# A change to a kernel

A Trainium2 kernel in raw Bass. Each change is traced through the code before it is run; then its result is given, and at the end why.

## The inputs

From the reference program:

~~~python
kernel_name = 'mk_vit_tower_d1_tok_img256_r4_248e32'
~~~

The reference program's inputs, by name, type and shape:

~~~text
x: float32 [32, 64, 64, 64]
L0_tok_ln_q_w: float32 [64]
L0_tok_ln_q_b: float32 [64]
L0_tok_Wq: float32 [64, 64]
L0_tok_ln_kv_w: float32 [64]
L0_tok_ln_kv_b: float32 [64]
L0_tok_Wkv: float32 [128, 64]
L0_tok_proj_w: float32 [64, 64]
L0_tok_proj_b: float32 [64]
L0_attn_Wx: float32 [64, 128]
L0_attn_bx: float32 [128]
L0_attn_Wbc: float32 [64, 256]
L0_attn_bbc: float32 [256]
L0_attn_Wd: float32 [64, 128]
L0_attn_bd: float32 [128]
L0_attn_Wy: float32 [128, 64]
L0_attn_by: float32 [64]
L0_ffn_w1s: float32 [255, 64]
L0_ffn_b1s: float32 [255]
L0_ffn_w2s: float32 [255, 64, 64]
L0_ffn_b2s: float32 [255, 64]
~~~

## The kernel

This version passes the check below. Parts that the changes do not touch are left out, as marked.

~~~python
import numpy as np
import concourse.bass as bass
from concourse import mybir
from contextlib import ExitStack
F32 = mybir.dt.float32
F32R = mybir.dt.float32r
ALU = mybir.AluOpType
ACT = mybir.ActivationFunctionType
AX = mybir.AxisListType
P = 128
B, C, HW = 32, 64, 64
S = 4
TH = HW // S
TOK = TH * TH
NP = S * S
HEADS = 8
HD = C // HEADS
PIX = HW * HW
TILES = B // 2
CH = 512
# ... lines 21 to 27 stand in the diff
        return ctx.enter_context(nc.psum_tensor(name, [P, CH], F32))
# ... lines 29 to 36 stand in the diff
    va = sb("va", [P, NCH, CH])
    half_px = sb("half_px", [P, TH, 2, HW])
# ... lines 39 to 43 left out
    msq = sb("msq", [P, CH])
    rkv = sb("rkv", [P, CH])
# ... lines 46 to 60 left out
    sel = sb("sel", [P, 2, 32])
    msel = sb("msel", [P, 2, 32])
# ... lines 63 to 70 stand in the diff
    LOADS, CENTRED, MASKS = 16 * 6, 8, 32
    with ExitStack() as wctx:
        wsem = lambda n: wctx.enter_context(nc.semaphore(n))
        zeroed, loaded, masks, scaled, prod, folded = (wsem(n) for n in
            ("w_zeroed", "w_loaded", "w_masks", "w_scaled", "w_prod", "w_folded"))
        with nc.Block(no_gpsimd_drain=True) as block:
            @block.sync
            def _(sp):
                for b in range(2):
                    sp.dma_start(vec[C * b:C * b + C, 0:5], A["tok_vectors"]).then_inc(loaded, 16)
                sp.dma_start(x[:, 0, :], x_v[0, :, :]).then_inc(x_in[0], 16)
                sp.wait_ge(zeroed, 2)
                for b in range(2):
# ... lines 84 to 86 left out
                    sp.dma_start(w_ld[s, :, s], w).then_inc(loaded, 16)
                    sp.dma_start(w_out[o, s], w[:, 3, :]).then_inc(loaded, 16)
# ... lines 89 to 92 left out
            def _(pool):
                g = nc.gpsimd
                n = [0]
                def step(ins):
                    ins.then_inc(masks, 1)
                    n[0] += 1
                    pool.wait_ge(masks, n[0])
                def band(view, fill_outside, lo_base, lo_pat, lo_mul, hi_base, hi_pat, hi_mul):
                    step(g.affine_select(out=view, in_=view, compare_op=ALU.is_ge, fill=fill_outside, base=lo_base,
                                         pattern=lo_pat, channel_multiplier=lo_mul))
                    step(g.affine_select(out=view, in_=view, compare_op=ALU.is_ge, fill=fill_outside, base=hi_base,
                                         pattern=hi_pat, channel_multiplier=hi_mul))
# ... lines 105 to 109 left out
                step(g.affine_select(out=cen[:, :], in_=cen[:, :], compare_op=ALU.not_equal, fill=1.0, base=0,
                                     pattern=[[-1, P]], channel_multiplier=1))
# ... lines 112 to 148 left out
            def _(pe):
# ... lines 150 to 154 left out
                nc.tensor.matmul(b_k[1][:, 1:2], w_ld[:, 2, :], vec[:, 3:4], start=True, stop=True).then_inc(prod, 1)
                pe.wait_ge(folded, 6)
                nc.tensor.matmul(b_v[0][:, 0:1], w_ld[:, 3, :], vec[:, 6:7], start=True, stop=True).then_inc(prod, 1)
    names = (
        "px_halved px_quartered pooled pooled_squared pooled_biased q_moments q_mean_sq q_var q_ln q_rstd q_product "
        "q_scaled q_ready squared moments square_sums kv_mean_sq kv_var kv_clamped kv_ln kv_rstd kv_product v_copied "
        "qk_ready scores scores_scaled scores_max scores_shifted exps exp_sum exp_recip exps_scaled weights "
        "a_spread va_ready halved quartered paired folded attn_out h1_ready")
    done = {n: sem(n) for n in names.split()}
    block = ctx.enter_context(nc.Block(no_gpsimd_drain=True))
    def live(t):
        return 0 <= t < TILES
# ... lines 167 to 172 stand in the diff
            sp.wait_ge(done["kv_product"], NCH * (t - NX + 1))
            sp.wait_ge(done["moments"], t - NX + 1)
# ... lines 175 to 180 stand in the diff
        def square(t, part):
            if not live(t):
                return
            if part == 0:
                act.wait_ge(x_in[t % NX], 16 * (t // NX + 1))
                if t > 0:
                    act.wait_ge(done["square_sums"], t)
            a.activation(x_sq[:, 2 * part:2 * part + 2, :], x[:, t % NX, 1024 * part:1024 * part + 1024].rearrange("p (j n) -> p j n", n=CH),
                         ACT.Square).then_inc(done["squared"], 1)
        def pool_square(t):
# ... lines 191 to 195 left out
            a.activation(rs2[:, TOK:2 * TOK], rs2[:, 0:TOK], ACT.Square, scale=NP ** -0.5).then_inc(done["pooled_squared"], 1)
# ... lines 197 to 262 left out
        for t in range(TILES + 2):
# ... lines 264 to 281 left out
            square(t, 1)
            copy_v(t - 1, 5)
# ... lines 284 to 289 stand in the diff
        H2 = TH // 2
        def halve(t, h):
            if not live(t):
                return
            pool.wait_ge(x_in[t % NX], 16 * (t // NX + 1))
            v = x[:, t % NX, :].rearrange("p (h s w) -> p h s w", s=S, w=HW)
            s = slice(H2 * h, H2 * h + H2)
            if t > 0:
                pool.wait_ge(done["px_quartered"], 2 * (t - 1) + h + 1)
            g.tensor_tensor(half_px[:, s, :, :], v[:, s, 0:2, :], v[:, s, 2:4, :], ALU.add).then_inc(done["px_halved"], 1)
        def quarter(t, h):
# ... lines 301 to 303 left out
            pool.wait_ge(done["px_halved"], 2 * t + h + 1)
            if t > 0:
                pool.wait_ge(done["pooled"], t)
            g.tensor_tensor(quarter_px[:, s, :], half_px[:, s, 0, :], half_px[:, s, 1, :], ALU.add).then_inc(done["px_quartered"], 1)
# ... lines 308 to 316 left out
        def fold_row(t, e):
# ... lines 318 to 324 left out
            g.tensor_tensor(dst, p1[:, :, :, 0, :], p1[:, :, :, 1, :], ALU.add).then_inc(done["quartered"], 1)
        def fold_pairs(t):
# ... lines 327 to 332 left out
            g.tensor_tensor(pre3[:, :, :], p2[:, :, 0:2], p2[:, :, 2:4], ALU.add).then_inc(done["paired"], 1)
        def fold_last(t):
            if not live(t):
                return
            pool.wait_ge(done["paired"], t + 1)
# ... lines 338 to 344 stand in the diff
            quarter(t, 0)
            halve(t, 1)
# ... lines 347 to 351 left out
    @block.vector
    def _(v):
        d = nc.vector
        def slot(n):
# ... lines 356 to 431 left out
        def weigh(t):
# ... lines 433 to 438 left out
            for h in range(2):
                d.tensor_tensor(hs(a_sb, h), hs(b_s, h), hb(rc, h), ALU.mult).then_inc(done["weights"], 1)
        def q_var(t):
# ... lines 442 to 444 left out
            d.scalar_tensor_tensor(rq[:, :], rq[:, :], -1.0, b_x[:, TOK:2 * TOK], ALU.mult, ALU.add).then_inc(done["q_var"], 1)
        def q_scale(t):
# ... lines 447 to 452 left out
            d.tensor_tensor(qs[:, :], b_x[:, 0:TOK], rq[:, :], ALU.mult).then_inc(done["q_scaled"], 1)
        def finish(t):
            if not live(t):
                return
            v.wait_ge(done["attn_out"], t + 1)
# ... lines 458 to 472 stand in the diff
            va_mul(t - 3, 4)
# ... lines 474 to 479 stand in the diff
            scale_exps(t - 2)
            va_mul(t - 3, 6)
# ... lines 482 to 485 left out
            va_mul(t - 3, 7)
# ... lines 487 to 492 stand in the diff
        def kv(t, n):
# ... lines 494 to 496 left out
            if n == 0:
                pe.wait_ge(x_in[t % NX], 16 * (t // NX + 1))
            m = NCH * t + n
            if m > 1:
                pe.wait_ge(done["qk_ready"], m - 1)
                pe.wait_ge(done["v_copied"], m - 1)
# ... lines 503 to 505 left out
            mm(b_k[i][HI, :], w_kv[HI, 0, HI], px(t, j, HI), start=True, stop=True).then_inc(done["kv_product"], 1)
# ... lines 507 to 547 left out
        def q_moments(t):
# ... lines 549 to 553 left out
            mm(b_x[:, :], avg_px[:, :], rs2[:, :], start=True, stop=True).then_inc(done["q_moments"], 1)
        def q_mm(t):
# ... lines 556 to 558 left out
            mm(b_x[:, 0:TOK], gq[:, :], rs2[:, 0:TOK], start=True, stop=True).then_inc(done["q_product"], 1)
        def out_mm(t):
# ... lines 561 to 563 left out
            if t + 3 < TILES:
                pe.wait_ge(done["kv_mean_sq"], t + 4)
            else:
# ... lines 567 to 584 stand in the diff
            spread(t - 2, 1)
            kv(t, 0)
            scores(t - 1, 1)
            q_mm(t)
# ... lines 589 to 600 stand in the diff
BLK = 128
TOKENS = B * TOK
NBLK = (TOKENS + GRP * (BLK - 1)) // BLK
NBLK += -NBLK % 8
X0, P0, H0, ID0 = 0, 64, 76, 140
KT = 7
# ... lines 607 to 635 stand in the diff
    right, left = (sb(n, [P, QC]) for n in ("right", "left"))
    grp = sb("grp", [P, QC])
    group_no, region = sb("group_no", [P, GRP]), sb("region", [P, GRP])
    hot = sb("hot", [P, QC + 1, GRP], BF16)
    tri, one = sb("tri", [P, P], BF16), sb("one", [P, P], BF16)
    base = sb("base", [P, 2, GRP])
    rank, slot, slot_i = sb("rank", [P, QC, GRP]), sb("slot", [P, QC]), sb("slot_i", [P, 2, QC], I32)
    fill = sb("fill", [P, ROW])
    iop, ones = sb("iop", [P, 1]), sb("ones", [P, GRP])
    count, blocks, block_end, ended, steps_on = (sb(n, [P, GRP]) for n in ("count", "blocks", "block_end", "ended", "steps_on"))
    blocks_i, lead, lead_on = sb("blocks_i", [P, GRP], I32), sb("lead", [P, GRP + 1]), sb("lead_on", [P, GRP])
    block_group, block_row, block_lead = (sb(n, [P, 1]) for n in ("block_group", "block_row", "block_lead"))
# ... lines 648 to 683 stand in the diff
            sp.dma_start(dst, src).then_inc(table, 16)
            n += 16
        sp.wait_ge(consts, CONST_ALL)
        spare = rows_d[SPARE * BLK:SPARE * BLK + BLK, :]
        sp.dma_start(spare, fill[:, :]).then_inc(filled, 16)
        w2 = A["w2T"]
# ... lines 690 to 714 left out
        sp.wait_ge(filled, 16)
        heads = rows_d[0:SPARE * BLK, :].rearrange("(g r) c -> g (r c)", g=GRP)
        pads = spare[0:BLK - 1, :].rearrange("(o r) c -> o (r c)", o=1)
        sp.dma_start(heads[:, 0:(BLK - 1) * ROW], pads.broadcast_to([GRP, (BLK - 1) * ROW])).then_inc(filled, 16)
        sp.wait_ge(filled, 32)
        table_loads[0] = n
    @block.gpsimd
    def _(pool):
        g = nc.gpsimd
        n = [0]
        def step(ins):
            ins.then_inc(consts, 1)
            n[0] += 1
# ... lines 728 to 736 stand in the diff
        step(g.iota(base[:, 0, :], pattern=[[REG * BLK, GRP]], base=BLK - 1, channel_multiplier=0, allow_small_or_imprecise_dtypes=True))
        step(g.memset(tri[:, :], 1.0))
        step(g.affine_select(out=tri[:, :], in_=tri[:, :], compare_op=ALU.is_ge, fill=0.0, base=-1, pattern=[[1, P]], channel_multiplier=-1))
        step(g.memset(one[:, :], 1.0))
        step(g.memset(ones[:, :], 1.0))
        step(g.iota(iop[:, :], pattern=[[0, 1]], base=0, channel_multiplier=1, allow_small_or_imprecise_dtypes=True))
        step(g.memset(fill[:, :], 0.0))
        step(g.iota(fill[:, ID0:ID0 + 1].bitcast(I32), pattern=[[0, 1]], base=TOKENS, channel_multiplier=0))
        step(g.memset(wt[:, :, 6, :], 0.0))
        v = wt[:, :, 6, :]
        step(g.affine_select(out=v, in_=v, compare_op=ALU.not_equal, fill=1.0, base=-(H0 - 16), pattern=[[0, GRP], [-1, C]], channel_multiplier=1))
# ... lines 748 to 750 left out
        def done(ins):
            ins.then_inc(weights, 1)
# ... lines 753 to 775 left out
        def scatter(c):
# ... lines 777 to 781 left out
            for k in range(QC):
                g.indirect_dma_start(rows_d, bass.IndirectOffsetOnAxis(ap=slot_i[:, c % 2, k:k + 1], axis=0), pay[:, c % 2, k, :], None).then_inc(scattered[c % 2], 16)
        for c in range(CHN):
            path_weights(c)
            scatter(c)
# ... lines 787 to 798 stand in the diff
            i = 2 * c + k
            act.wait_ge(centred2, i + 1)
            if i > 0:
                act.wait_ge(var2, i)
            a.activation(sq2[:, :], b_l2[:, 0:TOK], ACT.Square).then_inc(squared2, 1)
        def log_var2(c, k):
# ... lines 805 to 807 left out
            act.wait_ge(var2, i + 1)
            if i > 0:
                act.wait_ge(norm2, i)
            a.activation(r2[:, :], b_l2[:, TOK:2 * TOK], ACT.Ln, bias=eps[:, :]).then_inc(ln2, 1)
        def recip_std2(c, k):
            if not live(c):
                return
            act.wait_ge(ln2, 2 * c + k + 1)
# ... lines 816 to 889 left out
        def keep_x(c, k):
# ... lines 891 to 893 left out
            if c > 1:
                act.wait_ge(scattered[c % 2], 16 * QC * (c // 2))
            a.activation(turned_rows(c, k, X0), b_t[:, 0:TOK].rearrange("p (f b c) -> p f b c", f=2, b=2), ACT.Copy).then_inc(x_kept, 1)
        def keep_logits(c, k, b):
            if not live(c):
                return
            act.wait_ge(logits, 2 * c + k + 1)
# ... lines 901 to 903 left out
            a.activation(lg[:, c % 2, n:n + 2, :], b_g[:, b, :].rearrange("p (f n) -> p f n", f=2), ACT.Copy).then_inc(logits_kept, 1)
        def path_mags(c):
# ... lines 906 to 909 left out
            if c > 1:
                act.wait_ge(scattered[c % 2], 16 * QC * (c // 2))
# ... lines 912 to 918 stand in the diff
            delta_exp(t - 2, 1)
            recip_std2(t - 1, 0)
# ... lines 921 to 946 left out
            square2(t, 0)
            log_var3(t - 2, 1)
# ... lines 949 to 978 stand in the diff
                return
            i = 2 * c + k
            v.wait_ge(rstd2, i + 1)
            if i > 1:
                v.wait_ge(proj_c, i - 1)
                v.wait_ge(proj_d, i - 1)
            d.tensor_tensor(xn2[:, i % 2, :], b_l2[:, 0:TOK], r2[:, :], ALU.mult).then_inc(norm2, 1)
        def gate(c, k):
            if not live(c):
                return
            i = 2 * c + k
            v.wait_ge(proj_bx, i + 1)
            v.wait_ge(one_minus, i + 1)
            d.scalar_tensor_tensor(two(om[:, i % 2, :]), b_p2[:, :, 0:TOK], b_p[:, 1:2], two(om[:, i % 2, :]), ALU.add, ALU.mult).then_inc(gated, 1)
# ... lines 993 to 1047 left out
        def one_hot(c):
# ... lines 1049 to 1057 left out
            d.tensor_tensor(hot[:, 0:QC, :], grp[:, :].rearrange("p (n o) -> p n o", o=1).broadcast_to([P, QC, GRP]),
                            group_no[:, :].rearrange("p (o g) -> p o g", o=1).broadcast_to([P, QC, GRP]), ALU.is_equal).then_inc(hot_ready, 1)
        def slots(c):
# ... lines 1061 to 1064 left out
            d.tensor_tensor(rank[:, :, :], b_t[:, 0:QC * GRP].rearrange("p (n g) -> p n g", g=GRP),
                            base[:, q, :].rearrange("p (o g) -> p o g", o=1).broadcast_to([P, QC, GRP]), ALU.add).then_inc(ranks_used, 1)
            d.tensor_tensor(base[:, 1 - q, :], b_t[:, QC * GRP:(QC + 1) * GRP], base[:, q, :], ALU.add).then_inc(ranks_used, 1)
            v.wait_ge(ranks_used, 2 * c + 2)
            d.tensor_tensor(rank[:, :, :], rank[:, :, :], hot[:, 0:QC, :], ALU.mult).then_inc(rank_hot, 1)
            v.wait_ge(rank_hot, c + 1)
            if c > 1:
                v.wait_ge(scattered[c % 2], 16 * QC * (c // 2))
# ... lines 1073 to 1079 stand in the diff
            normalise3(t - 2, 0)
            choose_rest(t - 3)
            normalise2(t - 1, 1)
            gate(t - 1, 0)
# ... lines 1084 to 1093 left out
        def step(ins):
            ins.then_inc(steps, 1)
            n[0] += 1
            v.wait_ge(steps, n[0])
        total = base[:, CHN % 2, :]
# ... lines 1099 to 1123 left out
    def _(pe):
        mm = nc.tensor.matmul
# ... lines 1126 to 1132 left out
        def spread2(c, k):
            if not live(c):
                return
            pe.wait_ge(squared2, 2 * c + k + 1)
            mm(b_l2[:, TOK:2 * TOK], avg[:, :], sq2[:, :], start=True, stop=True).then_inc(var2, 1)
        def project_bx(c, k):
            if not live(c):
                return
            i = 2 * c + k
            pe.wait_ge(norm2, i + 1)
            if i > 0:
                pe.wait_ge(h2_ready, i)
            for at, kind in ((0, 1), (TOK, 0)):
                for b in range(2):
                    j = mm(b_p2[:, b, at:at + TOK], w_p[half(b), kind, :], xn2[half(b), i % 2, :], start=True, stop=True)
            j.then_inc(proj_bx, 1)
        def project_c(c, k):
# ... lines 1150 to 1152 left out
            pe.wait_ge(driven, i + 1)
            for b in range(2):
                j = mm(b_p2[:, b, 0:TOK], w_p[half(b), 2, :], xn2[half(b), i % 2, :], start=True, stop=True)
            j.then_inc(proj_c, 1)
        def project_d(c, k):
# ... lines 1158 to 1166 stand in the diff
            for b in range(2):
                j = mm(b_d[:, TOK * b:TOK * b + TOK], w_d[:, b, :], xn2[:, i % 2, :], start=True, stop=True)
            j.then_inc(proj_d, 1)
        def project_y(c, k):
            if not live(c):
                return
            pe.wait_ge(gated_y, 2 * c + k + 1)
            if 2 * c + k == 0:
                pe.wait_ge(consts, CONST_LN)
            i = 2 * c + k
            for b in range(2):
                mm(b_p2[half(b), 0, TOK:2 * TOK], w_y[:, :], y[:, TOK * b:TOK * b + TOK], start=True, stop=False)
            mm(b_p2[:, 0, TOK:2 * TOK], ident[:, :], h1[:, TOK * i:TOK * i + TOK], start=False, stop=True).then_inc(y_out, 1)
# ... lines 1180 to 1202 left out
        def centre3(c, k):
            if not live(c):
                return
            i = 2 * c + k
            pe.wait_ge(h2_ready, i + 1)
            if i > 0:
                pe.wait_ge(norm3, i)
            mm(b_l3[:, 0:TOK], cen[:, :], h2[:, i % 2, :], start=True, stop=True).then_inc(centred3, 1)
# ... lines 1211 to 1215 left out
        def score(c, k):
# ... lines 1217 to 1222 left out
            else:
                pe.wait_ge(parts, 10)
                pe.wait_ge(consts, CONST_ROUTE)
# ... lines 1226 to 1230 left out
            j.then_inc(logits, 1)
        def ranks(c):
# ... lines 1233 to 1237 left out
            n = (QC + 1) * GRP
            mm(b_t[:, 0:n], tri[:, :], flat, start=True, stop=False)
# ... lines 1240 to 1246 stand in the diff
            project_c(t - 2, 1)
            spread2(t - 1, 1)
            turn_x(t - 3, 1)
            project_y(t - 2, 1)
            score(t - 2, 0)
            centre3(t - 2, 1)
            project_bx(t - 1, 0)
# ... lines 1254 to 1267 left out
        for at, col in ((0, block_group), (P, block_row), (2 * P, block_lead)):
# ... lines 1269 to 1271 left out
def mix_blocks(nc, ctx, block, routed, wt, gid, row0, ident, rows_d, out_d):
    def sb(name, shape, dt=F32):
        return ctx.enter_context(nc.sbuf_tensor(name, shape, dt))
    def sem(name):
        return ctx.enter_context(nc.semaphore(name))
# ... lines 1277 to 1292 left out
    tables_ready, scattered, table, logits_kept, table_loads = routed
# ... lines 1294 to 1297 left out
    def steps_of(eng, step, skew, ahead=0):
# ... lines 1299 to 1326 left out
        def step(k, j):
            m = TURN * k + j
            for h in range(2):
                if there(m):
                    b, i = 2 * m + h, 2 * j + h
                    v.wait_ge(weighed, m + 1)
                    if due(b - RING + 1):
                        v.wait_ge(turned_a, b - RING + 1)
                        v.wait_ge(turned_b, b - RING + 1)
                    d.tensor_tensor(xs[:, i % RING, :, :], rows[:, i, X0:X0 + C].rearrange("p (o c) -> p o c", o=1).broadcast_to([P, UNITS, C]),
                                    rows[:, i, P0:P0 + UNITS].rearrange("p (u o) -> p u o", o=1).broadcast_to([P, UNITS, C]), ALU.mult).then_inc(scaled, 1)
                if there(m - 1):
                    b, i = 2 * m - 2 + h, (2 * j - 2 + h) % ROWS
                    v.wait_ge(turned_b, b + 1)
                    if due(m - 2):
                        v.wait_ge(mixed, m - 2)
                    d.tensor_copy(xsT[:, i % RING, 4:KT, :], turned[h][1][:, 0:3 * P].rearrange("p (u n) -> p u n", u=3)).then_inc(kept_b, 1)
            if there(m - 2):
                v.wait_ge(mixed, m - 1)
                if due(m - 3):
                    v.wait_ge(back, m - 3)
                d.tensor_copy(oT[:, j % 2, :], ob[j % 2][:, 0:P]).then_inc(mixed_kept, 1)
# ... lines 1349 to 1355 left out
        def step(k, j):
            m = TURN * k + j
            if there(m + 1):
                n = (j + 1) % TURN
                q = k if j + 1 < TURN else k + 1
                for i in (2 * n, 2 * n + 1):
                    act.wait_ge(rows_in[i], 16 * (q + 1))
                a.activation(rows[:, 2 * n:2 * n + 2, P0:P0 + UNITS], rows[:, 2 * n:2 * n + 2, P0:P0 + UNITS], ACT.Gelu).then_inc(weighed, 1)
            for h in range(2):
                if there(m):
                    b, i = 2 * m + h, 2 * j + h
                    g = act.value_load(gid[0:1, b:b + 1] if isinstance(b, int) else gid[0:1, bass.ds(b, 1)], min_val=0, max_val=GRP - 1)
                    if due(m - 1):
                        act.wait_ge(mixed, m - 1)
                    a.activation(w_cur[:, i % RING, :, :], wt[:, bass.ds(g, 1), :, :].rearrange("p o k c -> p (o k) c"), ACT.Copy).then_inc(w_kept, 1)
                    act.wait_ge(turned_a, b + 1)
                    a.activation(xsT[:, i % RING, 0:4, :], turned[h][0][:, :].rearrange("p (u n) -> p u n", u=4), ACT.Copy).then_inc(kept_a, 1)
            if there(m - 2):
                i = (2 * j - 4) % ROWS
                act.wait_ge(back, m - 1)
                q = k if j >= 2 else k - 1
                if due(q):
                    act.wait_ge(written[i], 16 * q)
                    act.wait_ge(written[i + 1], 16 * q)
                a.activation(orow[:, i:i + 2, :], rb[j % 2][:, 0:P].rearrange("p (b c) -> p b c", b=2), ACT.Copy).then_inc(back_kept, 1)
        steps_of(act, step, 2, 1)
    @block.tensor
    def _(pe):
        mm = nc.tensor.matmul
        def step(k, j):
            m = TURN * k + j
            for h in range(2):
                if there(m):
                    b, i = 2 * m + h, 2 * j + h
                    pe.wait_ge(scaled, b + 1)
                    if due(b - 1):
                        pe.wait_ge(kept_a, b - 1)
                    for u in range(4):
                        t = nc.tensor.transpose(turned[h][0][:, P * u:P * u + P], xs[:, i % RING, 2 * u:2 * u + 2, :].rearrange("p a c -> p (a c)"), ident[:, :])
                    t.then_inc(turned_a, 1)
                    if due(b - 1):
                        pe.wait_ge(kept_b, b - 1)
                    for u in range(2):
                        nc.tensor.transpose(turned[h][1][:, P * u:P * u + P], xs[:, i % RING, 8 + 2 * u:10 + 2 * u, :].rearrange("p a c -> p (a c)"), ident[:, :])
                    pe.wait_ge(weighed, m + 1)
                    nc.tensor.transpose(turned[h][1][:, 2 * P:3 * P], rows[:, i, 16:ROW], ident[:, :]).then_inc(turned_b, 1)
            if there(m - 1):
                i = (2 * j - 2) % RING
                pe.wait_ge(kept_a, 2 * m)
                pe.wait_ge(kept_b, 2 * m)
                pe.wait_ge(w_kept, 2 * m)
                if due(m - 2):
                    pe.wait_ge(mixed_kept, m - 2)
                for u in range(KT):
                    for h in range(2):
                        t = mm(ob[(j + 1) % 2][C * h:C * h + C, 0:P], w_cur[:, i + h, u, :], xsT[:, i + h, u, :], start=u == 0, stop=u == KT - 1)
                t.then_inc(mixed, 1)
            if there(m - 2):
                pe.wait_ge(mixed_kept, m - 1)
                if due(m - 3):
                    pe.wait_ge(back_kept, m - 3)
                nc.tensor.transpose(rb[j % 2][:, 0:P], oT[:, j % 2, :], ident[:, :]).then_inc(back, 1)
        pe.wait_ge(tables_ready, 2)
        pe.wait_ge(logits_kept, 4 * CHN)
# ... lines 1420 to 1429 left out
            pool.wait_ge(written[i], 16 * TURNS)
def program(nc, A, out):
# ... lines 1432 to 1445 stand in the diff
        return [node]
    return [node] + preorder(2 * node + 1, level + 1) + preorder(2 * node + 2, level + 1)
_INS = ["x", "L0_attn_Wy", "L0_attn_by", "L0_ffn_b2s"]
def kernel(**inputs):
    import concourse.bacc as bacc
    from concourse.bass_utils import run_bass_kernel_spmd
    arrays = {n: np.ascontiguousarray(inputs[n]) for n in _INS}
    order = preorder()
    arrays["tok_weights"] = np.ascontiguousarray(np.concatenate([np.asarray(inputs["L0_tok_" + n]) for n in ("Wq", "Wkv", "proj_w")]).T)
# ... lines 1455 to 1461 left out
    A = {n: nc.dram_tensor("in_" + n, a.shape, mybir.dt.from_np(a.dtype), kind="ExternalInput").ap() for n, a in arrays.items()}
# ... lines 1463 to 1466 left out
~~~

## The check

Each version is built for the chip and then run in the instruction-level simulator with its race detector on. The run must end, and the outputs must be finite and agree with the reference within bounds. A version can fail by a data race, a semaphore race, a deadlock, NaN or inf, wrong values, a read of memory that it has not written, or a refusal by the build. The simulator fills memory that was never written with NaN and refuses most reads of bytes that still belong to an earlier tile.

## Change 1, to the kernel above

~~~diff
--- before.py
+++ after.py
@@ -21,7 +21,43 @@
 NCH = PIX // CH
 ORDER = [0, 4, 2, 6, 1, 5, 3, 7]
 EPS = 1e-5
-def tokenizer(nc, ctx, A, h1, avg, cen):
+NX = 3
+N_ST = 128
+DELTA_TOP = 80.0
+BF16 = mybir.dt.bfloat16
+def front(nc, ctx, banks, x):
+    f = {}
+    for slot, parts in ((1, (("w_p", (4, N_ST), F32), ("w_d", (2, N_ST), F32), ("w_y", (C,), F32), ("b_p", (5,), F32), ("top_d", (1,), F32), ("top", (1,), F32),
+                             ("eps", (1,), F32), ("part_on", (3,), F32), ("xn2", (2, TOK), F32), ("mag", (2 * TOK,), F32), ("decay", (2, 2 * TOK), F32),
+                             ("om", (2, 2 * TOK), F32))),
+                        (2, (("w1", (256,), F32), ("b1", (256,), F32), ("b1_rest", (256,), F32), ("b1_part", (3, 256), BF16), ("b1_sel", (3, 256), BF16),
+                             ("b1_sum", (256,), BF16), ("sq2", (TOK,), F32), ("r2", (TOK,), F32), ("drive", (2 * TOK,), F32), ("states", (2 * TOK,), F32),
+                             ("y", (2 * TOK,), F32))),
+                        (0, (("lg", (2, 8, 256), F32),))):
+        at = 0
+        for name, shape, dt in parts:
+            n = int(np.prod(shape))
+            words = n // 2 if dt == BF16 else n
+            v = x[:, slot, at:at + words]
+            at += words
+            if dt == BF16:
+                v = v.bitcast(BF16)
+            if len(shape) == 2:
+                v = v.rearrange("p (a b) -> p a b", b=shape[1])
+            if len(shape) == 3:
+                v = v.rearrange("p (a b c) -> p a b c", b=shape[1], c=shape[2])
+            f[name] = v
+    f["proj"] = banks.enter_context(nc.psum_tensor("s_proj", [P, 2, CH], F32))
+    for n in ("delta", "ln2"):
+        f["bank_" + n] = banks.enter_context(nc.psum_tensor("s_" + n, [P, CH], F32))
+    for n in ("zeroed loaded negated parts mask centred2 squared2 var2 ln2 rstd2 norm2 proj_bx proj_c proj_d "
+              "below_top exp_delta softplus decayed one_minus gated driven scanned gated_y").split():
+        f["is_" + n] = ctx.enter_context(nc.semaphore("r_" + n))
+    return f
+FRONT_LOADS, ZEROED = 16 * 12, 5
+def half(b):
+    return slice(C * b, C * b + C)
+def tokenizer(nc, ctx, A, h1, avg, cen, x, f):
     def sb(name, shape, dt=F32):
         return ctx.enter_context(nc.sbuf_tensor(name, shape, dt))
     def bank(name):
@@ -29,8 +65,6 @@
     def sem(name):
         return ctx.enter_context(nc.semaphore(name))
     x_v = A["x"].rearrange("(t b) c h w -> t (b c) (h w)", b=2)
-    NX = 3
-    x = sb("x_px", [P, NX, PIX])
     x_sq = sb("x_sq", [P, NCH, CH])
     v_sb = sb("v_sb", [P, 2, NCH, CH])
     qk = sb("qk", [P, NCH, CH])
@@ -63,8 +97,8 @@
     e_f = va[:, 0:2, :].rearrange("p a (b m) -> p (a b) m", m=P)
     e_sw = sb("e_sw", [P, NCH, P])
     eps = sb("eps", [P, 1])
-    b_k = [bank(f"b_k{i}") for i in range(2)]
-    b_v = [bank(f"b_v{i}") for i in range(2)]
+    b_k = [f["proj"][:, i, :] for i in range(2)]
+    b_v = [f["bank_delta"], f["bank_ln2"]]
     b_a = [bank(f"b_a{i}") for i in range(2)]
     b_s, b_x = bank("b_s"), bank("b_x")
     x_in = [sem(f"x_in{i}") for i in range(NX)]
@@ -167,6 +201,13 @@
     def px(t, j, s=slice(0, P)):
         return x[s, t % NX, CH * j:CH * j + CH]
     LO, HI = slice(0, C), slice(C, P)
+    def slot_free(eng, tile):
+        eng.wait_ge(done["kv_product"], NCH * (tile + 1))
+        eng.wait_ge(done["moments"], tile + 1)
+        eng.wait_ge(done["squared"], 4 * (tile + 1))
+        eng.wait_ge(done["px_halved"], 2 * (tile + 1))
+    b_p2, b_d, b_l2 = f["proj"], f["bank_delta"], f["bank_ln2"]
+    two = lambda a: a.rearrange("p (b t) -> p b t", b=2)
     @block.sync
     def _(sp):
         for t in range(NX, TILES):
@@ -175,6 +216,22 @@
             sp.wait_ge(done["squared"], 4 * (t - NX + 1))
             sp.wait_ge(done["px_halved"], 2 * (t - NX + 1))
             sp.dma_start(x[:, t % NX, :], x_v[t, :, :]).then_inc(x_in[t % NX], 16)
+        loaded = f["is_loaded"]
+        slot_free(sp, TILES - 3)
+        w = A["scan_weights"].rearrange("c (k n) -> c k n", k=4)
+        for b in range(2):
+            sp.dma_start(f["w_p"][half(b), :, :], w).then_inc(loaded, 16)
+        sp.dma_start(f["b_p"][:, 0:4], A["scan_biases"]).then_inc(loaded, 16)
+        for b in range(2):
+            sp.dma_start(f["b_p"][half(b), 4:5], A["L0_attn_by"].rearrange("(c o) -> c o", o=1)).then_inc(loaded, 16)
+        sp.dma_start(f["w_y"][:, :], A["L0_attn_Wy"]).then_inc(loaded, 16)
+        sp.wait_ge(f["is_zeroed"], ZEROED)
+        slot_free(sp, TILES - 2)
+        for b in range(2):
+            sp.dma_start(f["w_d"][half(b), b, :], w[:, 3, :]).then_inc(loaded, 16)
+        for b in range(2):
+            sp.dma_start(f["b1"][C * b:C * b + 3, 0:NODES], A["b1r"].broadcast_to([3, NODES])).then_inc(loaded, 16)
+            sp.dma_start(f["w1"][half(b), 0:NODES], A["w1T"]).then_inc(loaded, 16)
     @block.scalar
     def _(act):
         a = nc.scalar
@@ -284,6 +341,34 @@
             kv_clamp(t - 1)
             copy_v(t - 1, 6)
             q_mean(t)
+        mag, sq2, r2, b_p, eps2 = (f[n] for n in "mag sq2 r2 b_p eps".split())
+        act.wait_ge(f["is_zeroed"], ZEROED)
+        act.wait_ge(f["is_centred2"], 1)
+        a.activation(sq2[:, :], b_l2[:, 0:TOK], ACT.Square).then_inc(f["is_squared2"], 1)
+        act.wait_ge(f["is_var2"], 1)
+        a.activation(r2[:, :], b_l2[:, TOK:2 * TOK], ACT.Ln, bias=eps2[:, :]).then_inc(f["is_ln2"], 1)
+        act.wait_ge(f["is_ln2"], 1)
+        a.activation(r2[:, :], r2[:, :], ACT.Exp, scale=-0.5).then_inc(f["is_rstd2"], 1)
+        act.wait_ge(f["is_negated"], 1)
+        act.wait_ge(f["is_proj_d"], 1)
+        a.activation(mag[:, :], b_d[:, :], ACT.Relu, scale=-1.0, bias=f["top_d"][:, :]).then_inc(f["is_below_top"], 1)
+        act.wait_ge(f["is_below_top"], 1)
+        a.activation(mag[:, :], mag[:, :], ACT.Exp, scale=-1.0, bias=f["top"][:, :]).then_inc(f["is_exp_delta"], 1)
+        act.wait_ge(f["is_exp_delta"], 1)
+        a.activation(mag[:, :], mag[:, :], ACT.Ln, bias=1.0).then_inc(f["is_softplus"], 1)
+        act.wait_ge(f["is_softplus"], 1)
+        a.activation(f["decay"][:, 0, :], mag[:, :], ACT.Exp, scale=-1.0).then_inc(f["is_decayed"], 1)
+        act.wait_ge(f["is_centred2"], 2)
+        a.activation(sq2[:, :], b_l2[:, 0:TOK], ACT.Square).then_inc(f["is_squared2"], 1)
+        act.wait_ge(f["is_decayed"], 1)
+        a.activation(f["om"][:, 0, :], f["decay"][:, 0, :], ACT.Identity, scale=-1.0, bias=1.0).then_inc(f["is_one_minus"], 1)
+        act.wait_ge(f["is_var2"], 2)
+        act.wait_ge(f["is_norm2"], 1)
+        a.activation(r2[:, :], b_l2[:, TOK:2 * TOK], ACT.Ln, bias=eps2[:, :]).then_inc(f["is_ln2"], 1)
+        act.wait_ge(f["is_ln2"], 2)
+        a.activation(r2[:, :], r2[:, :], ACT.Exp, scale=-0.5).then_inc(f["is_rstd2"], 1)
+        act.wait_ge(f["is_centred2"], 3)
+        a.activation(sq2[:, :], b_l2[:, 0:TOK], ACT.Square).then_inc(f["is_squared2"], 1)
     @block.gpsimd
     def _(pool):
         g = nc.gpsimd
@@ -338,7 +423,16 @@
             if t > 0:
                 pool.wait_ge(done["attn_out"], t)
             g.tensor_tensor(pre4[:, :], pre3[:, :, 0], pre3[:, :, 1], ALU.add).then_inc(done["folded"], 1)
+        def part_masks():
+            part_on, mask = f["part_on"], f["is_mask"]
+            slot_free(pool, TILES - 3)
+            g.memset(part_on[:, :], 0.0).then_inc(mask, 1)
+            for b in range(2):
+                pool.wait_ge(mask, b + 1)
+                g.affine_select(out=part_on[:, :], in_=part_on[:, :], compare_op=ALU.not_equal, fill=1.0, base=-C * b, pattern=[[-1, 3]], channel_multiplier=1).then_inc(mask, 1)
         for t in range(TILES + 4):
+            if t == TILES + 1:
+                part_masks()
             halve(t, 0)
             fold_row(t - 4, 0)
             fold_rows(t - 4, 1)
@@ -458,15 +552,71 @@
             v.wait_ge(done["pooled_biased"], t + 1)
             dst = h1[:, TOK * t:TOK * t + TOK]
             d.tensor_tensor(dst, b_x[:, 0:TOK], dst, ALU.add).then_inc(done["h1_ready"], 1)
+        def zero_front():
+            zeroed = f["is_zeroed"]
+            slot_free(v, TILES - 2)
+            d.memset(f["w_d"][:, :, :], 0.0).then_inc(zeroed, 1)
+            d.memset(f["b1"][:, :], 0.0).then_inc(zeroed, 1)
+            d.memset(f["eps"][:, :], EPS).then_inc(zeroed, 1)
+            d.memset(f["top"][:, :], DELTA_TOP).then_inc(zeroed, 1)
+            d.memset(f["w1"][:, NODES:256], 0.0).then_inc(zeroed, 1)
+        def delta_limit():
+            v.wait_ge(f["is_loaded"], FRONT_LOADS)
+            d.tensor_scalar(f["top_d"][:, :], f["b_p"][:, 3:4], -1.0, DELTA_TOP, ALU.mult, ALU.add).then_inc(f["is_negated"], 1)
+        def bias_parts(first):
+            b1, rest, part, sel, total, parts = (f[n] for n in "b1 b1_rest b1_part b1_sel b1_sum is_parts".split())
+            if first:
+                d.tensor_copy(part[:, 0, :], b1[:, :]).then_inc(parts, 1)
+                v.wait_ge(parts, 1)
+                d.tensor_tensor(rest[:, :], b1[:, :], part[:, 0, :], ALU.subtract).then_inc(parts, 1)
+                v.wait_ge(parts, 2)
+                d.tensor_copy(part[:, 1, :], rest[:, :]).then_inc(parts, 1)
+                v.wait_ge(parts, 3)
+                d.tensor_tensor(rest[:, :], rest[:, :], part[:, 1, :], ALU.subtract).then_inc(parts, 1)
+                return
+            v.wait_ge(parts, 4)
+            d.tensor_copy(part[:, 2, :], rest[:, :]).then_inc(parts, 1)
+            v.wait_ge(parts, 5)
+            v.wait_ge(f["is_mask"], 3)
+            for i in range(3):
+                d.tensor_scalar(sel[:, i, :], part[:, i, :], f["part_on"][:, i:i + 1], None, ALU.mult).then_inc(parts, 1)
+            v.wait_ge(parts, 8)
+            d.tensor_tensor(total[:, :], sel[:, 0, :], sel[:, 1, :], ALU.add).then_inc(parts, 1)
+            v.wait_ge(parts, 9)
+            d.tensor_tensor(total[:, :], total[:, :], sel[:, 2, :], ALU.add).then_inc(parts, 1)
+        def normalise_first(i):
+            v.wait_ge(f["is_rstd2"], i + 1)
+            d.tensor_tensor(f["xn2"][:, i, :], b_l2[:, 0:TOK], f["r2"][:, :], ALU.mult).then_inc(f["is_norm2"], 1)
+        def scan_first():
+            om, decay, drive, states, y, b_p = (f[n] for n in "om decay drive states y b_p".split())
+            v.wait_ge(f["is_proj_bx"], 1)
+            v.wait_ge(f["is_one_minus"], 1)
+            d.scalar_tensor_tensor(two(om[:, 0, :]), b_p2[:, :, 0:TOK], b_p[:, 1:2], two(om[:, 0, :]), ALU.add, ALU.mult).then_inc(f["is_gated"], 1)
+            v.wait_ge(f["is_gated"], 1)
+            d.scalar_tensor_tensor(two(drive[:, :]), b_p2[:, :, TOK:2 * TOK], b_p[:, 0:1], two(om[:, 0, :]), ALU.add, ALU.mult).then_inc(f["is_driven"], 1)
+            v.wait_ge(f["is_driven"], 1)
+            v.wait_ge(f["is_decayed"], 1)
+            for b in range(2):
+                s = slice(TOK * b, TOK * b + TOK)
+                d.tensor_tensor_scan(states[:, s], decay[:, 0, s], drive[:, s], 0.0, ALU.mult, ALU.add).then_inc(f["is_scanned"], 1)
+            v.wait_ge(f["is_scanned"], 2)
+            v.wait_ge(f["is_proj_c"], 1)
+            d.scalar_tensor_tensor(two(y[:, :]), b_p2[:, :, 0:TOK], b_p[:, 2:3], two(states[:, :]), ALU.add, ALU.mult).then_inc(f["is_gated_y"], 1)
         for t in range(TILES + 4):
+            first = t == TILES + 2
             qk_mul(t - 2, 5)
             va_mul(t - 3, 0)
             va_mul(t - 3, 1)
+            if first:
+                delta_limit()
+                bias_parts(True)
             qk_mul(t - 2, 6)
             q_var(t - 1)
             qk_mul(t - 2, 7)
             va_mul(t - 3, 2)
             va_mul(t - 3, 3)
+            if first:
+                normalise_first(0)
             scale_scores(t - 2)
             q_scale(t - 1)
             scores_max(t - 2)
@@ -474,6 +624,8 @@
             shift_scores(t - 2)
             qk_mul(t - 1, 0)
             va_mul(t - 3, 5)
+            if first:
+                bias_parts(False)
             qk_mul(t - 1, 1)
             sum_exps(t - 2)
             qk_mul(t - 1, 2)
@@ -487,6 +639,11 @@
             pool_last(t)
             qk_mul(t - 1, 4)
             kv_var(t - 1)
+            if t == TILES:
+                zero_front()
+            if first:
+                normalise_first(1)
+                scan_first()
     @block.tensor
     def _(pe):
         mm = nc.tensor.matmul
@@ -567,18 +724,62 @@
                 pe.wait_ge(done["kv_var"], TILES)
                 pe.wait_ge(done["h1_ready"], t)
             mm(b_x[:, 0:TOK], w_out[:, :], pre4[:, :], start=True, stop=True).then_inc(done["attn_out"], 1)
+        def centre_first(i):
+            if i > 0:
+                pe.wait_ge(f["is_norm2"], i)
+            else:
+                pe.wait_ge(done["v_copied"], NCH * TILES)
+                pe.wait_ge(done["h1_ready"], 3)
+            mm(b_l2[:, 0:TOK], cen[:, :], h1[:, TOK * i:TOK * i + TOK], start=True, stop=True).then_inc(f["is_centred2"], 1)
+        def variance_first(i):
+            pe.wait_ge(f["is_squared2"], i + 1)
+            mm(b_l2[:, TOK:2 * TOK], avg[:, :], f["sq2"][:, :], start=True, stop=True).then_inc(f["is_var2"], 1)
+        def delta_first(i):
+            if i == 0:
+                pe.wait_ge(f["is_loaded"], FRONT_LOADS)
+            else:
+                pe.wait_ge(f["is_below_top"], i)
+            pe.wait_ge(f["is_norm2"], i + 1)
+            for b in range(2):
+                j = mm(b_d[:, TOK * b:TOK * b + TOK], f["w_d"][:, b, :], f["xn2"][:, i, :], start=True, stop=True)
+            j.then_inc(f["is_proj_d"], 1)
+        def inputs_first():
+            pe.wait_ge(done["qk_ready"], NCH * TILES)
+            pe.wait_ge(f["is_norm2"], 1)
+            for at, kind in ((0, 1), (TOK, 0)):
+                for b in range(2):
+                    j = mm(b_p2[:, b, at:at + TOK], f["w_p"][half(b), kind, :], f["xn2"][half(b), 0, :], start=True, stop=True)
+            j.then_inc(f["is_proj_bx"], 1)
+        def outputs_first():
+            pe.wait_ge(f["is_driven"], 1)
+            for b in range(2):
+                j = mm(b_p2[:, b, 0:TOK], f["w_p"][half(b), 2, :], f["xn2"][half(b), 0, :], start=True, stop=True)
+            j.then_inc(f["is_proj_c"], 1)
         for t in range(TILES + 4):
             kv(t - 1, 1)
             mean(t - 1)
             kv(t - 1, 2)
+            if t == TILES + 2:
+                delta_first(0)
             spread(t - 3, 3)
             kv(t - 1, 3)
             out_mm(t - 4)
+            if t == TILES + 1:
+                centre_first(0)
+            if t == TILES + 2:
+                centre_first(1)
+                inputs_first()
+                variance_first(1)
+                centre_first(2)
+                delta_first(1)
+                outputs_first()
             kv(t - 1, 4)
             square_sum(t - 1)
             scores(t - 1, 0)
             kv(t - 1, 5)
             spread(t - 2, 0)
+            if t == TILES + 1:
+                variance_first(0)
             kv(t - 1, 6)
             q_moments(t)
             kv(t - 1, 7)
@@ -589,12 +790,9 @@
             spread(t - 2, 2)
 I32 = mybir.dt.int32
 U32 = mybir.dt.uint32
-BF16 = mybir.dt.bfloat16
-N_ST = 128
 NODES = 255
 LEVELS = 8
 NT = TILES * 4
-DELTA_TOP = 80.0
 ROW = 144
 UNITS = 12
 GRP = 32
@@ -607,29 +805,15 @@
 REG = TOKENS // BLK + 1
 SPARE = GRP * REG
 CHN, QC = TILES // 2, 8
-def scan_and_route(nc, ctx, banks, A, h1, avg, cen, wt, gid, row0, ident, rows_d):
+def scan_and_route(nc, ctx, banks, A, h1, avg, cen, f, wt, gid, row0, ident, rows_d):
     def sb(name, shape, dt=F32):
         return ctx.enter_context(nc.sbuf_tensor("r_" + name, shape, dt))
     def sem(name):
         return ctx.enter_context(nc.semaphore("r_" + name))
-    w_p = sb("w_p", [P, 4, N_ST])
-    w_d = sb("w_d", [P, 2, N_ST])
-    w_y = sb("w_y", [P, C])
-    b_p = sb("b_p", [P, 5])
-    top_d, top = sb("top_d", [P, 1]), sb("top", [P, 1])
-    w1 = sb("w1", [P, 256])
-    b1 = sb("b1", [P, 256])
-    b1_rest = sb("b1_rest", [P, 256])
-    b1_part = sb("b1_part", [P, 3, 256], BF16)
-    b1_sel = sb("b1_sel", [P, 3, 256], BF16)
-    b1_sum = sb("b1_sum", [P, 256], BF16)
-    part_on = sb("part_on", [P, 3])
-    eps = sb("eps", [P, 1])
-    sq2, r2, sq3, r3 = (sb(n, [P, TOK]) for n in ("sq2", "r2", "sq3", "r3"))
-    xn2, xn3, h2 = (sb(n, [P, 2, TOK]) for n in ("xn2", "xn3", "h2"))
-    mag, drive, states, y = (sb(n, [P, 2 * TOK]) for n in ("mag", "drive", "states", "y"))
-    decay, om = (sb(n, [P, 2, 2 * TOK]) for n in ("decay", "om"))
-    lg = sb("lg", [P, 2, QC, 256])
+    w_p, w_d, w_y, b_p, top_d, top, w1, b1_sum, eps = (f[n] for n in "w_p w_d w_y b_p top_d top w1 b1_sum eps".split())
+    sq2, r2, xn2, mag, drive, states, y, decay, om, lg = (f[n] for n in "sq2 r2 xn2 mag drive states y decay om lg".split())
+    sq3, r3 = (sb(n, [P, TOK]) for n in ("sq3", "r3"))
+    xn3, h2 = (sb(n, [P, 2, TOK]) for n in ("xn3", "h2"))
     pay = sb("pay", [P, 2, QC, ROW])
     bits = sb("bits", [P, 2, LEVELS - 1, QC])
     pw = sb("pw", [P, 2, QC, 2])
@@ -648,36 +832,26 @@
     lead_row = sb("lead_row", [1, P])
     def bank(name, n=1):
         return banks.enter_context(nc.psum_tensor("s_" + name, [P, n, CH], F32))
-    b_p2, b_g = bank("proj", 2), bank("logits", 2)
-    b_d, b_l2, b_l3, b_t = (bank(n)[:, 0, :] for n in ("delta", "ln2", "ln3", "turn"))
-    zeroed, loaded, consts, negated, parts, filled, table, wt_ready = (sem(n) for n in "zeroed loaded consts negated parts filled table wt_ready".split())
-    centred2, squared2, var2, ln2, rstd2, norm2 = (sem(n + "2") for n in "centred squared var ln rstd norm".split())
+    b_p2, b_d, b_l2, b_g = f["proj"], f["bank_delta"], f["bank_ln2"], bank("logits", 2)
+    b_l3, b_t = (bank(n)[:, 0, :] for n in ("ln3", "turn"))
+    consts, filled, table, wt_ready = (sem(n) for n in "consts filled table wt_ready".split())
+    parts, centred2, squared2, var2, ln2, rstd2, norm2, proj_bx, proj_c, proj_d = (f["is_" + n] for n in
+        "parts centred2 squared2 var2 ln2 rstd2 norm2 proj_bx proj_c proj_d".split())
+    below_top, exp_delta, softplus, decayed, one_minus, gated, driven, scanned, gated_y = (f["is_" + n] for n in
+        "below_top exp_delta softplus decayed one_minus gated driven scanned gated_y".split())
     centred3, squared3, var3, ln3, rstd3, norm3 = (sem(n + "3") for n in "centred squared var ln rstd norm".split())
-    proj_bx, proj_c, proj_d = (sem("proj_" + n) for n in ("bx", "c", "d"))
-    below_top, exp_delta, softplus, decayed, one_minus, gated, driven, scanned, gated_y, y_out, h2_ready = (sem(n) for n in
-        "below_top exp_delta softplus decayed one_minus gated driven scanned gated_y y_out h2_ready".split())
+    y_out, h2_ready = sem("y_out"), sem("h2_ready")
     h_rows, h_kept, x_rows, x_kept, logits, logits_kept = (sem(n) for n in "h_rows h_kept x_rows x_kept logits logits_kept".split())
     chosen, magnitudes, grouped, hot_ready, ranked, ranks_used, rank_hot, slotted, slots_ready, weights, steps, group_row, tables_ready = (sem(n) for n in
         "chosen magnitudes grouped hot_ready ranked ranks_used rank_hot slotted slots_ready weights steps group_row tables_ready".split())
     scattered = [sem(f"scattered{q}") for q in range(2)]
     block = ctx.enter_context(nc.Block(no_gpsimd_drain=True))
-    LOADS, ZEROED = 16 * 12, 5
-    CONST_LN, CONST_MASKS, CONST_ROUTE, CONST_ALL = 2, 5, 14, 18
+    CONST_LN, CONST_ROUTE, CONST_ALL = 2, 11, 15
     def live(c):
         return 0 <= c < CHN
-    def half(b):
-        return slice(C * b, C * b + C)
     table_loads = [0]
     @block.sync
     def _(sp):
-        w = A["scan_weights"].rearrange("c (k n) -> c k n", k=4)
-        for b in range(2):
-            sp.dma_start(w_p[half(b), :, :], w).then_inc(loaded, 16)
-        sp.dma_start(w_y[:, :], A["L0_attn_Wy"]).then_inc(loaded, 16)
-        sp.wait_ge(zeroed, ZEROED)
-        for b in range(2):
-            sp.dma_start(w_d[half(b), b, :], w[:, 3, :]).then_inc(loaded, 16)
-            sp.dma_start(b1[C * b:C * b + 3, 0:NODES], A["b1r"].broadcast_to([3, NODES])).then_inc(loaded, 16)
         n = 0
         def ld(dst, src):
             nonlocal n
@@ -728,9 +902,6 @@
             pool.wait_ge(consts, n[0])
         step(g.memset(ident[:, :], 0.0))
         step(g.affine_select(out=ident[:, :], in_=ident[:, :], compare_op=ALU.not_equal, fill=1.0, base=0, pattern=[[-1, P]], channel_multiplier=1))
-        step(g.memset(part_on[:, :], 0.0))
-        for b in range(2):
-            step(g.affine_select(out=part_on[:, :], in_=part_on[:, :], compare_op=ALU.not_equal, fill=1.0, base=-C * b, pattern=[[-1, 3]], channel_multiplier=1))
         step(g.memset(hot[:, QC, :], 0.0))
         step(g.iota(group_no[:, :], pattern=[[1, GRP]], base=0, channel_multiplier=0, allow_small_or_imprecise_dtypes=True))
         step(g.iota(region[:, :], pattern=[[REG * BLK, GRP]], base=BLK - 1, channel_multiplier=0, allow_small_or_imprecise_dtypes=True))
@@ -787,12 +958,6 @@
     @block.scalar
     def _(act):
         a = nc.scalar
-        act.preload_act_table_set("natural_log_exp_and_others")
-        act.dma_start(b_p[:, 0:4], A["scan_biases"]).then_inc(loaded, 16)
-        for b in range(2):
-            act.dma_start(b_p[half(b), 4:5], A["L0_attn_by"].rearrange("(c o) -> c o", o=1)).then_inc(loaded, 16)
-            act.dma_start(w1[half(b), 0:NODES], A["w1T"]).then_inc(loaded, 16)
-        act.wait_ge(zeroed, ZEROED)
         def square2(c, k):
             if not live(c):
                 return
@@ -912,7 +1077,7 @@
                 act.wait_ge(weights, 9 * (c - 1))
             a.activation(pay[:, q, :, P0:P0 + 6], lg[:, q, :, 0:6], ACT.Abs).then_inc(magnitudes, 1)
             a.activation(pw[:, q, :, :], lg[:, q, :, 6:8], ACT.Abs).then_inc(magnitudes, 1)
-        for t in range(CHN + 3):
+        for t in range(2, CHN + 3):
             recip_std3(t - 3, 1)
             delta_kept(t - 2, 1)
             log_var2(t - 1, 0)
@@ -949,30 +1114,6 @@
     @block.vector
     def _(v):
         d = nc.vector
-        d.memset(w_d[:, :, :], 0.0).then_inc(zeroed, 1)
-        d.memset(b1[:, :], 0.0).then_inc(zeroed, 1)
-        d.memset(eps[:, :], EPS).then_inc(zeroed, 1)
-        d.memset(top[:, :], DELTA_TOP).then_inc(zeroed, 1)
-        d.memset(w1[:, NODES:256], 0.0).then_inc(zeroed, 1)
-        v.wait_ge(loaded, LOADS)
-        d.tensor_scalar(top_d[:, :], b_p[:, 3:4], -1.0, DELTA_TOP, ALU.mult, ALU.add).then_inc(negated, 1)
-        v.wait_ge(zeroed, ZEROED)
-        v.wait_ge(negated, 1)
-        n = [0]
-        def part(ins):
-            ins.then_inc(parts, 1)
-            n[0] += 1
-            v.wait_ge(parts, n[0])
-        part(d.tensor_copy(b1_part[:, 0, :], b1[:, :]))
-        part(d.tensor_tensor(b1_rest[:, :], b1[:, :], b1_part[:, 0, :], ALU.subtract))
-        part(d.tensor_copy(b1_part[:, 1, :], b1_rest[:, :]))
-        part(d.tensor_tensor(b1_rest[:, :], b1_rest[:, :], b1_part[:, 1, :], ALU.subtract))
-        part(d.tensor_copy(b1_part[:, 2, :], b1_rest[:, :]))
-        v.wait_ge(consts, CONST_MASKS)
-        for i in range(3):
-            part(d.tensor_scalar(b1_sel[:, i, :], b1_part[:, i, :], part_on[:, i:i + 1], None, ALU.mult))
-        part(d.tensor_tensor(b1_sum[:, :], b1_sel[:, 0, :], b1_sel[:, 1, :], ALU.add))
-        part(d.tensor_tensor(b1_sum[:, :], b1_sum[:, :], b1_sel[:, 2, :], ALU.add))
         two = lambda a: a.rearrange("p (b t) -> p b t", b=2)
         def normalise2(c, k):
             if not live(c):
@@ -1073,7 +1214,9 @@
             d.tensor_reduce(slot[:, :], rank[:, :, :], AX.X, ALU.add).then_inc(slotted, 1)
             v.wait_ge(slotted, c + 1)
             d.tensor_copy(slot_i[:, q, :], slot[:, :]).then_inc(slots_ready, 1)
-        for t in range(CHN + 3):
+        normalise2(1, 0)
+        gate(0, 1)
+        for t in range(2, CHN + 3):
             drive_in(t - 2, 1)
             scan(t - 2, 1)
             gate_y(t - 2, 1)
@@ -1158,9 +1301,6 @@
             if not live(c):
                 return
             i = 2 * c + k
-            if i == 0:
-                pe.wait_ge(loaded, LOADS)
-                pe.wait_ge(negated, 1)
             pe.wait_ge(norm2, i + 1)
             if i > 0:
                 pe.wait_ge(below_top, i)
@@ -1240,7 +1380,12 @@
             for s in range(1, QC + 1):
                 j = mm(b_t[:, GRP * s:n], one[:, :], flat[:, 0:n - GRP * s], start=False, stop=s == QC)
             j.then_inc(ranked, 1)
-        for t in range(CHN + 3):
+        spread2(1, 0)
+        project_y(0, 0)
+        project_d(1, 0)
+        project_bx(0, 1)
+        centre3(0, 0)
+        for t in range(2, CHN + 3):
             centre2(t - 1, 1)
             spread3(t - 2, 0)
             turn_h(t - 3, 1)
@@ -1432,14 +1577,17 @@
     rows_d = nc.dram_tensor("rows_by_group", ((SPARE + 1) * BLK, ROW), F32, kind="Internal").ap()
     with ExitStack() as top:
         h1, avg, cen = (top.enter_context(nc.sbuf_tensor(n, [P, w], F32)) for n, w in (("h1", TILES * TOK), ("avg", P), ("cen", P)))
+        x = top.enter_context(nc.sbuf_tensor("x_px", [P, NX, PIX], F32))
+        banks = ExitStack()
+        f = front(nc, top, banks, x)
         with ExitStack() as ctx:
-            tokenizer(nc, ctx, A, h1, avg, cen)
+            tokenizer(nc, ctx, A, h1, avg, cen, x, f)
         wt = top.enter_context(nc.sbuf_tensor("wt", [P, GRP, KT, C], F32))
         gid, row0 = (top.enter_context(nc.sbuf_tensor(n, [1, P], I32)) for n in ("gid", "row0"))
         ident = top.enter_context(nc.sbuf_tensor("ident", [P, P], F32))
         with ExitStack() as ctx:
-            with ExitStack() as banks:
-                block, routed = scan_and_route(nc, ctx, banks, A, h1, avg, cen, wt, gid, row0, ident, rows_d)
+            block, routed = scan_and_route(nc, ctx, banks, A, h1, avg, cen, f, wt, gid, row0, ident, rows_d)
+            banks.close()
             mix_blocks(nc, ctx, block, routed, wt, gid, row0, ident, rows_d, out)
 def preorder(node=0, level=0):
     if level == LEVELS - 1:
~~~

### Trace

1. Hunks in order.
 - `front`: views `w_p`…`lg` over `x` slots 1, 2, 0; PSUM `s_proj` (2 banks), `s_delta`, `s_ln2`; semaphores `r_…`.
 - Tokenizer: `x` passed in; `b_k`, `b_v` become those four banks; `slot_free` added.
 - Sync: twelve loads. Scalar: LN and delta chain after its loop. Pool: `part_masks` at t=17.
 - Vector: `zero_front` at t=16; the rest at t=18. Tensor: `*_first` at t=17 and 18.
 - `scan_and_route`: buffers, banks and semaphores from `f`; loads, memsets and bias parts removed; CONST_* lowered; loops start at 2 with preludes.
 - `program`: `x`, `banks`, `f` outlive the tokenizer; `banks.close()` before `mix_blocks`.

2. Do the views fit and stay disjoint? A slot has 4096 words. Slot 1: 512+256+64+5+1+1+1+3+512+512+1024+1024 = 3915. Slot 2: 256·3+384+384+128+256+256+512·3 = 3712. Slot 0: 4096 exactly. Bf16 views take n//2 words at word boundaries, so they are aligned. They fit.

3. Space. PSUM in the tokenizer: 4 in `banks` + `b_a`×2 + `b_s` + `b_x` = 8 banks. In the scan: 4 + logits 2 + ln3 + turn = 8. `banks.close()` frees all before mixing. By tensor sizes alone, later SBUF grows by 49152 − 46892 = 2260 bytes, a small growth; the mixing allocations are left out, so no total is formed.

4. Are the slots free when written? Tiles 13, 14, 15 use slots 1, 2, 0. `slot_free(…, TILES - 3)` waits for kv_product 112, moments 14, squared 56, px_halved 28: the same four readers that gate the x reload. TILES−2 gives 120, 15, 60, 30. Vector's wait for tile 14 covers slot 1 also. Scalar and Tensor reach the slots only through `is_zeroed`, `is_loaded` or `is_norm2`, which follow those waits. `lg`, in slot 0, is first written in the later block. Closed.

5. Counts. Loads: w_p 2, b_p 1, `b_p` column 4 2, w_y 1, w_d 2, b1 2, w1 2 = 12, times 16 = FRONT_LOADS. Zeroing has five memsets, and SP waits for five before the w_d, b1 and w1 loads. `bias_parts` gives 4+1+3+1+1 = 10, matching `pe.wait_ge(parts, 10)`. `is_mask` is 1+2 = 3. Three pool steps left, so 14→11 and 18→15; CONST_LN 2 stays because `ident` comes first. Reading b1 after `is_loaded` 192 is ordered behind the memset through SP's wait.

6. Banks at the takeover. `centre_first(0)` at t=17 waits for `v_copied` 128, all 16·8 copies, so both `b_v` banks are drained; `b_d` is written later on the same PE queue. `inputs_first` waits for `qk_ready` 128 before reusing proj. The printed kv gate uses these same two counts. Closed.

7. Bank ln2 over three tiles. centre 0 → Square (squared2=1) → variance 0 → Ln, Exp → rstd2=1 → normalise 0 → norm2=1 → centre 1. Square 1 needs centred2≥2, and sq2 was read before var2=1. Variance 1 needs squared2≥2, after Ln 0 was awaited. Ln 1 waits for norm2≥1, protecting r2. centre 2 waits for norm2≥2; Square 2 waits for centred2≥3, after var2≥2. The Trainium skill says two engines must not touch one bank × quadrant together; each transfer here carries a semaphore.

8. delta and proj. delta 0 waits for loaded and norm2≥1; Relu waits for proj_d≥1 and `negated`; delta 1 waits for below_top≥1. `outputs_first` overwrites proj columns 0:TOK after driven≥1, when the gate and drive reads are complete; gate_y waits for proj_c. Every in-place step on one engine has its own wait, as the skill requires of Vector read-after-write.

9. Can t=17 deadlock? Tensor waits mid-iteration for squared2≥1, which Scalar issues only after its 18-trip loop. Scalar's last trip serves the exps of tile 15, needing Vector's `shift_scores(15)`. Before that Vector needs `va_mul(14,0…4)`, fed by `spread(14,·)`, whose last part precedes `centre_first(0)`. Some Scalar lines in that loop are left out; no printed line leads from them back to variance 0.

10. Can t=18 deadlock? `delta_first(0)` precedes `spread(15,3)` and waits for norm2=1. Vector reaches `normalise_first(0)` after `va_mul(15,0…3)`, apparently the chunks of spread 0 and 1, already issued at t=17. Act has rstd2=1 without trip 18's work. Then `spread(15,3)` and `out_mm(14)` precede `centre_first(2)`, which waits for norm2=2 at the end of Vector's trip; `va_mul(15,4…7)` and `finish(14)` therefore have their inputs. `scan_first` and `outputs_first` alternate on proj_bx, driven, proj_c with no cycle.

11. Are skipped scan trips fully replaced? Tensor: centre2, spread2 and project_d for i=0,1,2; project_bx 0,1; project_c 0; project_y 0; centre3 0, split between front and prelude. Vector: normalise 0,1 then 2; gate 0 then 1; drive, scan, gate_y 0. Scalar resumes with `delta_kept(0,1)` (proj_d≥2 is met) and `log_var2(1,0)`, fed by prelude `spread2(1,0)`. Its squares 0,1,2 are done, and `square2(t, 0)` is the second-last item of a trip.

12. Who raises `h2_ready` for tile 0, awaited by prelude `project_bx(0, 1)`? Its producer is left out. Vector's printed run from `gate_y(t - 2, 1)` to `gate(t - 1, 0)` has no such call, yet project_bx between those gates requires it, and Pool cannot read PSUM. That points to Scalar. If the prelude copies loop order, project_y(0,0) follows spread2(1,0), which needs square2(1,0); Scalar's h2 step must come after that square, hence after `log_var3` too, in trip t=2, which still runs. No loss shows.

13. Cycle in the prelude? Tensor `project_d(1, 0)` needs norm2≥3 and below_top≥2. Scalar trip 2 gives below_top 2 first, then rstd2 3; Vector normalises, having proj_c≥1 and proj_d≥1; `gate(0,1)` then waits for proj_bx≥2 and one_minus≥2. This moves forward.

14. Removed waits: project_d's `loaded` and `negated` were met in front by Tensor and by Scalar. The removed `zeroed` wait was met before Scalar's first square. The removed table preload is a scheduling choice; the tokenizer's own set is left out, and the skill says the back end places a load before each activation needing one.

15. Operands: Pool touches only SBUF `part_on`; PSUM reads are by Scalar and Vector, one PSUM tensor input each; DMAs target SBUF; all two-input Vector operations start at partition 0. Legal.

16. Weighing: no certain fault was found. The riskiest access is the takeover of `b_v[1]` by `centre_first(0)` while tile 15 is still in process; `pe.wait_ge(done["v_copied"], NCH * TILES)` closes it. The remaining risk is in left-out Scalar order and SBUF totals. The forecast is that the version will pass.

Verdict before the run: it passes the check (chance of passing: 83 in 100).

### Result

The version passed the check. It also gave the right result on a Trainium2 chip.

## Why change 1 passed

A near version failed with a semaphore race:

~~~text
SemaphoreRace: DVE (I-2843) waits for semaphore $101 r_loaded >= 96, which can be met by SP (I-253) (incremented it to 16), SP (I-254) (incremented it to 32), SP (I-255) (incremented it to 48), SP (I-256) (incremented it to 64), SP (I-257) (incremented it to 80), SP (I-258) (incremented it to 96) and also by SP (I-264) (incremented it to 112), SP (I-265) (incremented it to 128), SP (I-266) (incremented it to 144), SP (I-267) (incremented it to 160), SP (I-268) (incremented it to 176), SP (I-269) (incremented it to 192): on hardware the wait may pass after either.
~~~

From that version to this one:

~~~diff
--- before.py
+++ after.py
@@ -55,5 +55,5 @@
         f["is_" + n] = ctx.enter_context(nc.semaphore("r_" + n))
     return f
-LOADS, ZEROED = 16 * 12, 5
+FRONT_LOADS, ZEROED = 16 * 12, 5
 def half(b):
     return slice(C * b, C * b + C)
@@ -562,5 +562,5 @@
             d.memset(f["w1"][:, NODES:256], 0.0).then_inc(zeroed, 1)
         def delta_limit():
-            v.wait_ge(f["is_loaded"], LOADS)
+            v.wait_ge(f["is_loaded"], FRONT_LOADS)
             d.tensor_scalar(f["top_d"][:, :], f["b_p"][:, 3:4], -1.0, DELTA_TOP, ALU.mult, ALU.add).then_inc(f["is_negated"], 1)
         def bias_parts(first):
@@ -737,5 +737,5 @@
         def delta_first(i):
             if i == 0:
-                pe.wait_ge(f["is_loaded"], LOADS)
+                pe.wait_ge(f["is_loaded"], FRONT_LOADS)
             else:
                 pe.wait_ge(f["is_below_top"], i)
~~~

The easiest place to break was the wait on `r_loaded` in `delta_limit`. The closures inside `tokenizer` sit under its own `LOADS, CENTRED, MASKS = 16 * 6, 8, 32`. By Python scoping, the near version's `v.wait_ge(f["is_loaded"], LOADS)` therefore took the local 96, not the module's `16 * 12`. The message confirms it: DVE (I-2843) waits for `r_loaded >= 96`.

SP (I-253) to SP (I-258), which match in order the six loads before `sp.wait_ge(f["is_zeroed"], ZEROED)`, reach 96. SP (I-264) to SP (I-269) raise the same semaphore to 192, and SP does not wait on `r_loaded` between the groups. The rule among DMA increments of one semaphore is that an increment which a wait does not count must be ordered after the wait or after the increments that it counts. The DMA skill page agrees: DMAs in flight that share a semaphore can fill an earlier count.

`FRONT_LOADS, ZEROED = 16 * 12, 5` cannot be shadowed by that local. Twelve loads give exactly 192, so the wait needs all of them. `delta_first` had the same fault, likely: the message names only DVE. At 96, neither `w_d` nor `b1` would have been covered. The near version on a chip: not run.

The trace in hindsight. Step 5 decided it: twelve loads, 192. It never compared the tokenizer's local `LOADS` of 96, which the new name avoids.

Step 4 is false in "Scalar and Tensor reach the slots only through `is_zeroed`, `is_loaded` or `is_norm2`": `variance_first` reads `sq2` behind `is_squared2`. Scalar raises that after `is_zeroed`, so the closing holds.

The counts 3915, 3712 and 2260 recount correctly.

Steps 9 to 13 lean on left-out lines: the Scalar loop, `va_mul`, the call of `finish` (its body is printed), `delta_kept` and the producer of `h2_ready`. Step 12 guesses that producer's engine and order. The pass settles that SBUF space suffices and, for the simulator, that these orders end without deadlock; the chip run gave the right result.

To carry over. When code is moved into a function and waits on a count by a constant's name, check which binding that name has there, and that every increment the count leaves out is ordered after the wait or after the increments that it counts.
